# First raw-Bass version of a fused two-layer graph block: masked rank codes, mean aggregation, layer norms and decayed-neighbour product over 1024-row strips

A Trainium2 kernel in raw Bass, reviewed for correctness before it was run.

## The reference

~~~python
import numpy as np
import jax
import jax.numpy as jnp
def _softmax(x, axis=-1):
    return jax.nn.softmax(x, axis=axis)
def _gelu(x):
    return jax.nn.gelu(x, approximate=True)
def _silu(x):
    return jax.nn.silu(x)
def _sigmoid(x):
    return jax.nn.sigmoid(x)
def _layernorm(x, axis=-1, eps=1e-5):
    m = jnp.mean(x, axis=axis, keepdims=True)
    v = jnp.var(x, axis=axis, keepdims=True)
    return (x - m) / jnp.sqrt(v + eps)
def _scatter_add(tgt, idx, src, axis=0):
    return tgt.at[idx].add(src)
def _segment_sum(src, seg, n):
    return jax.ops.segment_sum(src, seg, n)
kernel_name = 'mk_adj_preln_d2_adj_64_a04720'
def setup_inputs(seed: int = 0):
    np.random.seed(seed)
    _w = jnp.asarray
    def _rec_inputs():
        import jax
        import jax.numpy as jnp
        _gk = jax.random.key(seed)
        x = -0.000929 + 1 * jax.random.normal(jax.random.fold_in(_gk, 1), (8192, 64), jnp.float32)
        _a = jax.random.bernoulli(jax.random.fold_in(_gk, 2), 0.00195312, (8192, 8192))
        _a = jnp.logical_or(_a, jnp.eye(8192, dtype=bool))
        _af = _a.astype(jnp.float32)
        _af = _af * jax.random.uniform(jax.random.fold_in(_gk, 3), (8192, 8192), jnp.float32, 0.05, 1)
        adj = _af
        return x, adj
    x, adj = _rec_inputs()
    def _L0_gnn_setup():
        import jax, jax.numpy as jnp
        import numpy as np
        N = 16384
        F = 64
        O = 64
        key = jax.random.key(seed)
        k1, k2, k3 = jax.random.split(key, 3)
        features = jax.random.normal(k1, (N, F), dtype=jnp.float32)
        adj = jax.random.uniform(k2, (N, N), dtype=jnp.float32)
        W = jax.random.normal(k3, (O, 2 * F), dtype=jnp.float32)
        return {'features': features, 'adj': adj, 'W': W}
    _L0_gnn_all = _L0_gnn_setup()
    _L0_gnn_in = {k: v for k, v in _L0_gnn_all.items() if k in ('W', )}
    del _L0_gnn_all
    def _L1_gnn_setup():
        import jax, jax.numpy as jnp
        import numpy as np
        N, D_IN, D_OUT = (8192, 64, 64)
        MAX_NEIGH = 100
        DECAY = 0.5
        key = jax.random.key(seed)
        k1, k2, k3, k4 = jax.random.split(key, 4)
        stdv = 1.0 / np.sqrt(D_OUT)
        inputs = {'input': jax.random.normal(k1, (N, D_IN), dtype=jnp.float32), 'adj': jax.random.randint(k2, (N, N), 0, 2).astype(jnp.float32), 'weight': jax.random.uniform(k3, (D_IN, D_OUT), minval=-stdv, maxval=stdv, dtype=jnp.float32), 'bias': jax.random.uniform(k4, (D_OUT,), minval=-stdv, maxval=stdv, dtype=jnp.float32)}
        return inputs
    _L1_gnn_all = _L1_gnn_setup()
    _L1_gnn_in = {k: v for k, v in _L1_gnn_all.items() if k in ('weight', 'bias', )}
    del _L1_gnn_all
    return {
        "x": x,
        "adj": adj,
        "L0_gnn_W": _L0_gnn_in["W"],
        "L1_gnn_weight": _L1_gnn_in["weight"],
        "L1_gnn_bias": _L1_gnn_in["bias"],
    }
def reference(x, adj, L0_gnn_W, L1_gnn_weight, L1_gnn_bias):
    import jax
    import jax.numpy as jnp
    def _L0_gnn_ref(features, adj, W):
        import jax, jax.numpy as jnp
        import numpy as np
        N = 16384
        F = 64
        O = 64
        deg = jnp.sum(adj, axis=1, keepdims=True)
        neigh = adj @ features / (deg + 1.0)
        data = jnp.concatenate([features, neigh], axis=-1)
        return data @ W.T
    def _L1_gnn_ref(input, adj, weight, bias):
        import jax, jax.numpy as jnp
        import numpy as np
        N, D_IN, D_OUT = (8192, 64, 64)
        MAX_NEIGH = 100
        DECAY = 0.5
        support = input @ weight
        mask = (adj != 0).astype(support.dtype)
        rank = jnp.cumsum(mask, axis=1)
        deg = rank[:, -1:]
        k = jnp.minimum(deg, float(MAX_NEIGH))
        pos = rank - (deg - k)
        w = mask * jnp.where(pos > 0, DECAY ** (k - pos), 0.0)
        out = w @ support + bias
        return out
    h = jnp.maximum(_layernorm(x, axis=-1), 0.0)
    x = x + _L0_gnn_ref(h, adj, L0_gnn_W)
    h = jnp.maximum(_layernorm(x, axis=-1), 0.0)
    x = x + _L1_gnn_ref(h, adj, L1_gnn_weight, L1_gnn_bias)
    return x
_drawn_inputs = setup_inputs
def setup_inputs(seed=0):
    import zlib
    import numpy as np
    out = dict(_drawn_inputs(seed))
    spreads = {}
    factors = {'L1_gnn_bias': 4.366}
    for name, (base, spread) in spreads.items():
        noise = np.random.default_rng([zlib.crc32(name.encode()), seed]).standard_normal(out[name].shape)
        drawn = base * np.exp(spread * noise) if base else spread * noise
        out[name] = jnp.asarray(drawn.astype(out[name].dtype))
    for name, factor in factors.items():
        out[name] = (out[name] * factor).astype(out[name].dtype)
    return out
~~~

## The kernel

A first version; none has passed the check yet.

The kernel streams the transposed adjacency once in groups of four 128-column tiles. From each group it takes the row sums, the first layer's neighbour product and, through two triangular matmuls kept in PSUM, a byte code of 100 minus the number of later neighbours. At each strip end it finishes layer one, normalises, and stores the second layer's support as a scaled fp16 high and low pair. A second pass reads the codes back, shifts them into bf16 exponents so that each one is a power of two, multiplies by the support and merges the two parts. Every engine runs its own program, all but GpSimd's with hardware loops, ordered by explicit semaphores and running counts.

~~~python
from contextlib import ExitStack
import concourse.bass as bass
from concourse import mybir
ALU = mybir.AluOpType
ACT = mybir.ActivationFunctionType
AX_X = mybir.AxisListType.X
RMAX = bass.bass_isa.ReduceOp.max
F32 = mybir.dt.float32
BF16 = mybir.dt.bfloat16
F16 = mybir.dt.float16
U8 = mybir.dt.uint8
I16 = mybir.dt.int16
P = 128
F = 64
CHUNK = 512
STRIP = 2 * CHUNK
TILES = STRIP // P
GROUP = 4
SLOTS = 4
MAX_NEIGH = 100
EPS = 1e-5
SUPPORT_SCALE = 512.0
LO_SCALE = 2048.0
CODE_UNIT = 128.0
UNSCALE = 2.0 ** (127 - MAX_NEIGH) / SUPPORT_SCALE
DVE_SHARE = 2560
def build_program(nc, x_t, adj_t, w_t, weight, bias, out_t):
    strips, groups = adj_t.shape[0], adj_t.shape[1]
    tiles = groups * GROUP
    blocks = groups // SLOTS
    assert groups % SLOTS == 0 and blocks >= 2 and strips >= 2 and tiles == strips * TILES
    chunk_tiles = tiles // 4
    codes = nc.dram_tensor("codes", (strips * groups, P, GROUP * STRIP), U8, kind="Internal").ap()
    adj_groups = adj_t.rearrange("s g p c -> (s g) p c")
    with ExitStack() as ctx:
        def sb(name, shape, dt):
            return ctx.enter_context(nc.sbuf_tensor(name, shape, dt))
        def psum(name):
            return ctx.enter_context(nc.psum_tensor(name, [P, CHUNK], F32))
        def sem(name):
            return ctx.enter_context(nc.semaphore(name))
        adj = sb("adj", [P, SLOTS, GROUP * STRIP], F32)
        mask = sb("mask", [P, 2, GROUP, STRIP], BF16)
        code = sb("code", [P, SLOTS, GROUP, STRIP], U8)
        deg_acc = sb("deg_acc", [P, GROUP * STRIP], F32)
        deg_part = sb("deg_part", [P, STRIP], F32)
        x_all = sb("x_all", [P, tiles, F], F32)
        h_all = sb("h_all", [P, tiles, F], F32)
        h_slot = sb("h_slot", [P, SLOTS, GROUP, F], F32)
        h_strip = sb("h_strip", [P, TILES, F], F32)
        support = sb("support", [P, tiles, 2 * F], F16)
        neigh_t = sb("neigh_t", [P, CHUNK], F32)
        feat_t = sb("feat_t", [F, STRIP], F32)
        t_a = sb("t_a", [P, TILES, F], F32)
        t_b = sb("t_b", [P, TILES, F], F32)
        t_c = sb("t_c", [P, TILES, F], F32)
        st = sb("st", [P, 11, 16], F32)
        ident = sb("ident", [P, P], F32)
        ones = sb("ones", [P, 1], F32)
        here = sb("here", [P, P], BF16)
        carry = sb("carry", [P, P], BF16)
        w1 = sb("w1", [F, F], F32)
        w2 = sb("w2", [P, 2, F], F32)
        wn = sb("wn", [F, F], F32)
        merge = sb("merge", [P, F], F32)
        bias_bc = sb("bias_bc", [P, F], F32)
        wm = sb("wm", [P, 8], F32)
        rank_ps = [psum("rank_a"), psum("rank_b")]
        l0_ps = psum("l0")
        deg_ps = psum("deg")
        tr_ps = ctx.enter_context(nc.psum_tensor("tr", [P, 2 * CHUNK], F32))
        agg_ps = psum("agg")
        sup_ps = psum("sup")
        lin_ps = tr_ps[:, 0:CHUNK]
        x_in = [sem(f"x_in{c}") for c in range(4)]
        par_in = sem("par_in")
        adj_in = [sem(f"adj_in{g}") for g in range(SLOTS)]
        h_in = [sem(f"h_in{g}") for g in range(SLOTS)]
        hs_in = sem("hs_in")
        code_out = [sem(f"code_out{g}") for g in range(SLOTS)]
        code_in = [sem(f"code_in{g}") for g in range(SLOTS)]
        out_done = sem("out_done")
        pool_chain = sem("pool_chain")
        consts = sem("consts")
        wmax_part = sem("wmax_part")
        wmax_all = sem("wmax_all")
        h_ready = sem("h_ready")
        mask_ready = sem("mask_ready")
        deg_added = sem("deg_added")
        rank_done = sem("rank_done")
        relu_done = sem("relu_done")
        l0_done = sem("l0_done")
        neigh_ready = sem("neigh_ready")
        deg_ready = sem("deg_ready")
        ht_ps = sem("ht_ps")
        agg_done = sem("agg_done")
        ht_ready = sem("ht_ready")
        lin_done = sem("lin_done")
        h1_ready = sem("h1_ready")
        h1t_ps = sem("h1t_ps")
        h1t_ready = sem("h1t_ready")
        sup_done = sem("sup_done")
        hi_done = sem("hi_done")
        res_ready = sem("res_ready")
        lo_done = sem("lo_done")
        var_ready = sem("var_ready")
        std_ready = sem("std_ready")
        dve_step = sem("dve_step")
        dec_dve = sem("dec_dve")
        dec_act = sem("dec_act")
        l1_done = sem("l1_done")
        o_act = sem("o_act")
        o_dve = sem("o_dve")
        fin_ps = sem("fin_ps")
        y_ready = sem("y_ready")
        feat_o = [neigh_t, deg_part[:, 0:CHUNK]]
        def mask_at(g, k):
            return mask[:, g % 2, k, :]
        block = ctx.enter_context(nc.Block())
        @block.sync
        def _(sp):
            for c in (3, 2, 1, 0):
                part = slice(c * chunk_tiles, (c + 1) * chunk_tiles)
                sp.dma_start(x_all[:, part, :], x_t[:, part, :]).then_inc(x_in[c], 16)
                if c == 3:
                    sp.dma_start(adj[:, 0, :], adj_groups[0]).then_inc(adj_in[0], 16)
            sp.dma_start(w1[:], w_t[0:F, :]).then_inc(par_in, 16)
            sp.wait_ge(consts, 1)
            sp.dma_start(w2[0:F, 0, :], w_t[F:2 * F, :]).then_inc(par_in, 16)
            sp.dma_start(w2[F:P, 1, :], w_t[F:2 * F, :]).then_inc(par_in, 16)
            sp.dma_start(wn[:], weight).then_inc(par_in, 16)
            sp.dma_start(bias_bc[:], bias.partition_broadcast(P)).then_inc(par_in, 16)
            def h_tiles(b, g):
                return h_all[:, bass.ds(tiles - GROUP - GROUP * SLOTS * b - GROUP * g, GROUP), :]
            for g in range(SLOTS):
                if g > 0:
                    sp.dma_start(adj[:, g, :], adj_groups[g]).then_inc(adj_in[g], 16)
            for g in range(SLOTS):
                sp.wait_ge(h_ready, 1 + GROUP * (g + 1) // (chunk_tiles + 1))
                sp.dma_start(h_slot[:, g], h_tiles(0, g)).then_inc(h_in[g], 16)
            sp.wait_ge(h_ready, 4)
            sp.dma_start(h_strip[:], h_all[:, 0:TILES, :]).then_inc(hs_in, 16)
            def load_block(s, b):
                for g in range(SLOTS):
                    n = s * groups + b * SLOTS + g
                    sp.wait_ge(mask_ready, n - SLOTS + 1)
                    sp.wait_ge(deg_added, n - SLOTS + 1)
                    sp.wait_ge(l0_done, n - SLOTS + 1)
                    sp.dma_start(adj[:, g, :], adj_groups[n]).then_inc(adj_in[g], 16)
                    sp.dma_start(h_slot[:, g], h_tiles(b, g)).then_inc(h_in[g], 16)
                    sp.wait_ge(relu_done, 2 * GROUP * (n - SLOTS + 1))
                    sp.dma_start(codes[n - SLOTS], code[:, g].rearrange("p k i -> p (k i)")).then_inc(code_out[g], 16)
            with sp.Fori(1, blocks) as b:
                load_block(0, b)
            with sp.Fori(1, strips) as s:
                load_block(s, 0)
                sp.wait_ge(ht_ps, s)
                sp.dma_start(h_strip[:], h_all[:, bass.ds(s * TILES, TILES), :]).then_inc(hs_in, 16)
                with sp.Fori(1, blocks) as b:
                    load_block(s, b)
            total = strips * groups
            for g in range(SLOTS):
                n = total + g
                sp.wait_ge(relu_done, 2 * GROUP * (n - SLOTS + 1))
                sp.dma_start(codes[n - SLOTS], code[:, g].rearrange("p k i -> p (k i)")).then_inc(code_out[g], 16)
            def code_slot(g):
                return adj[:, g, 0:STRIP].bitcast(U8)
            def load_codes(s, b, first):
                for g in range(SLOTS):
                    m = s * groups + b * SLOTS + g
                    if first and g == 0:
                        for q in range(SLOTS):
                            sp.wait_ge(code_out[q], 16 * blocks * (s + 1))
                    sp.wait_ge(dec_dve, m - SLOTS + 1)
                    sp.wait_ge(dec_act, m - SLOTS + 1)
                    sp.dma_start(code_slot(g), codes[s * groups + (groups - 1 - g) - b * SLOTS]).then_inc(code_in[g], 16)
            sp.wait_ge(mask_ready, total)
            sp.wait_ge(deg_added, total)
            sp.wait_ge(l0_done, total)
            for q in range(SLOTS):
                sp.wait_ge(code_out[q], 16 * blocks)
            for g in range(SLOTS):
                sp.dma_start(code_slot(g), codes[groups - 1 - g]).then_inc(code_in[g], 16)
            with sp.Fori(1, blocks) as b:
                load_codes(0, b, False)
            def store_out(s):
                sp.wait_ge(y_ready, s + 1)
                sp.dma_start(out_t[:, bass.ds(s * TILES, TILES), :], t_a[:]).then_inc(out_done, 16)
            with sp.Fori(1, strips) as s:
                load_codes(s, 0, True)
                with sp.Fori(1, blocks) as b:
                    load_codes(s, b, False)
                store_out(s - 1)
            store_out(strips - 1)
            sp.wait_ge(out_done, 16 * strips)
            for q in range(SLOTS):
                sp.wait_ge(code_out[q], 16 * blocks * strips)
        @block.gpsimd
        def _(pool):
            steps = [0]
            def link(ins):
                steps[0] += 1
                ins.then_inc(pool_chain, 1)
                pool.wait_ge(pool_chain, steps[0])
            def diagonal(t, value, base):
                link(nc.gpsimd.affine_select(out=t, in_=t, compare_op=ALU.not_equal, fill=value, base=base,
                                             pattern=[[-1, t.shape[1]]], channel_multiplier=1))
            link(nc.gpsimd.memset(w2[:], 0.0))
            link(nc.gpsimd.memset(ident[:], 0.0))
            diagonal(ident[:], 1.0, 0)
            link(nc.gpsimd.memset(ones[:], 1.0))
            link(nc.gpsimd.memset(here[:], -1.0))
            link(nc.gpsimd.affine_select(out=here[:], in_=here[:], compare_op=ALU.is_gt, fill=0.0, base=0,
                                         pattern=[[-1, P]], channel_multiplier=1))
            diagonal(here[:], float(MAX_NEIGH), 0)
            link(nc.gpsimd.memset(carry[:], -1.0))
            link(nc.gpsimd.affine_select(out=carry[:], in_=carry[:], compare_op=ALU.is_gt, fill=0.0, base=0,
                                         pattern=[[1, P]], channel_multiplier=-1))
            diagonal(carry[:], -1.0 - MAX_NEIGH, 0)
            link(nc.gpsimd.memset(merge[:], 0.0))
            diagonal(merge[:], UNSCALE, 0)
            diagonal(merge[:], UNSCALE / LO_SCALE, -F)
            nc.gpsimd.memset(wm[:], 0.0).then_inc(consts, 1)
            pool.wait_ge(wmax_part, 1)
            nc.gpsimd.partition_all_reduce(wm[:, 3:4], wm[:, 2:3], P, RMAX).then_inc(wmax_all, 1)
        @block.tensor
        def _(pe):
            def rank(s, b, g, k, first, start):
                n = s * groups + b * SLOTS + g
                step = 2 * (GROUP * n + k)
                if k == 0:
                    pe.wait_ge(mask_ready, n + 1)
                for c in range(2):
                    cols = slice(c * CHUNK, (c + 1) * CHUNK)
                    if not (first and start):
                        pe.wait_ge(relu_done, step + c - 1)
                    if not start:
                        prev = mask_at(g, k - 1) if k else mask_at(g + 1, GROUP - 1)
                        nc.tensor.matmul(rank_ps[c][:], carry[:], prev[:, cols], start=False, stop=True,
                                         skip_group_check=True)
                    nc.tensor.matmul(rank_ps[c][:], here[:], mask_at(g, k)[:, cols], start=start, stop=True,
                                     skip_group_check=True).then_inc(rank_done, 1)
            def l0(s, b, g, k, first, start):
                if k == 0:
                    pe.wait_ge(adj_in[g], 16 * (s * blocks + b + 1))
                    pe.wait_ge(h_in[g], 16 * (s * blocks + b + 1))
                if start and not first:
                    pe.wait_ge(neigh_ready, s)
                for c in range(2):
                    cols = slice(k * STRIP + c * CHUNK, k * STRIP + (c + 1) * CHUNK)
                    ins = nc.tensor.matmul(l0_ps[F * c:F * c + F, :], h_slot[:, g, GROUP - 1 - k, :],
                                           adj[:, g, cols], start=start, stop=True, skip_group_check=True)
                if k == GROUP - 1:
                    ins.then_inc(l0_done, 1)
            def end_products(s):
                pe.wait_ge(hs_in, 16 * s)
                for t in range(TILES):
                    ins = nc.tensor.transpose(tr_ps[0:F, t * P:(t + 1) * P], h_strip[:, t, :], ident[:])
                ins.then_inc(ht_ps, 1)
                pe.wait_ge(deg_ready, s)
                for t in range(TILES):
                    nc.tensor.matmul(deg_ps[:, t:t + 1], deg_part[:, t * P:(t + 1) * P], ones[:], start=True, stop=True)
                pe.wait_ge(neigh_ready, s)
                for t in range(TILES):
                    ins = nc.tensor.matmul(agg_ps[:, t * F:(t + 1) * F], neigh_t[:, (t % 4) * P:(t % 4 + 1) * P],
                                           w2[:, t // 4, :], start=True, stop=True)
                ins.then_inc(agg_done, 1)
            def end_linear(s):
                pe.wait_ge(ht_ready, s)
                for t in range(TILES):
                    ins = nc.tensor.matmul(lin_ps[:, t * F:(t + 1) * F], feat_t[:, t * P:(t + 1) * P], w1[:],
                                           start=True, stop=True)
                ins.then_inc(lin_done, 1)
            def end_h1t(s):
                pe.wait_ge(h1_ready, s)
                for t in range(TILES):
                    ins = nc.tensor.transpose(tr_ps[0:F, t * P:(t + 1) * P], t_c[:, t, :], ident[:])
                ins.then_inc(h1t_ps, 1)
            def end_support(s):
                pe.wait_ge(h1t_ready, s)
                for t in range(TILES):
                    ins = nc.tensor.matmul(sup_ps[:, t * F:(t + 1) * F], feat_t[:, t * P:(t + 1) * P], wn[:],
                                           start=True, stop=True)
                ins.then_inc(sup_done, 1)
            end_at = {(0, 1): end_products, (0, 3): end_linear, (2, 1): end_h1t, (2, 3): end_support}
            def sweep_block(s, b, first, start):
                for g in range(SLOTS):
                    for k in range(GROUP):
                        opening = start and g == 0 and k == 0
                        rank(s, b, g, k, first, opening)
                        l0(s, b, g, k, first, opening)
                        if start and not first and (g, k) in end_at:
                            end_at[g, k](s)
            pe.wait_ge(consts, 1)
            pe.wait_ge(par_in, 16 * 5)
            pe.wait_ge(wmax_all, 1)
            sweep_block(0, 0, True, True)
            with pe.Fori(1, blocks) as b:
                sweep_block(0, b, True, False)
            with pe.Fori(1, strips) as s:
                sweep_block(s, 0, False, True)
                with pe.Fori(1, blocks) as b:
                    sweep_block(s, b, False, False)
            for part in (end_products, end_linear, end_h1t, end_support):
                part(strips)
            o_ps = rank_ps
            def product_block(s, b, first, start):
                for g in range(SLOTS):
                    m = s * groups + b * SLOTS + g
                    pe.wait_ge(dec_dve, m + 1)
                    pe.wait_ge(dec_act, m + 1)
                    if start and g == 0 and not first:
                        pe.wait_ge(o_act, s)
                        pe.wait_ge(o_dve, s)
                    w = adj[:, g, 2 * STRIP:4 * STRIP].bitcast(BF16)
                    for k in reversed(range(GROUP)):
                        j = b * (SLOTS * GROUP) + g * GROUP + (GROUP - 1 - k)
                        for c in range(2):
                            ins = nc.tensor.matmul(o_ps[c][:], support[:, bass.ds(j, 1), :].rearrange("p a f -> p (a f)"),
                                                   w[:, k * STRIP + c * CHUNK:k * STRIP + (c + 1) * CHUNK],
                                                   start=start and g == 0 and k == GROUP - 1, stop=True,
                                                   skip_group_check=True)
                    ins.then_inc(l1_done, 1)
                    if start and g == 1 and not first:
                        merge_parts(s)
            def merge_parts(s):
                for t in range(TILES):
                    ins = nc.tensor.matmul(agg_ps[:, t * F:(t + 1) * F], feat_o[t // 4][:, (t % 4) * P:(t % 4 + 1) * P],
                                           merge[:], start=True, stop=True)
                ins.then_inc(fin_ps, 1)
            pe.wait_ge(lo_done, strips)
            product_block(0, 0, True, True)
            with pe.Fori(1, blocks) as b:
                product_block(0, b, True, False)
            with pe.Fori(1, strips) as s:
                product_block(s, 0, False, True)
                with pe.Fori(1, blocks) as b:
                    product_block(s, b, False, False)
            pe.wait_ge(o_act, strips)
            pe.wait_ge(o_dve, strips)
            merge_parts(strips)
        @block.scalar
        def _(act):
            def relu(s, b, g, k):
                n = s * groups + b * SLOTS + g
                step = 2 * (GROUP * n + k)
                for c in range(2):
                    act.wait_ge(rank_done, step + c + 1)
                    nc.scalar.activation(code[:, g, k, c * CHUNK:(c + 1) * CHUNK], rank_ps[c][:], ACT.Relu
                                         ).then_inc(relu_done, 1)
            def neigh_copy(s):
                act.wait_ge(l0_done, s * groups)
                nc.scalar.activation(neigh_t[:], l0_ps[:], ACT.Copy).then_inc(neigh_ready, 1)
            def ht_copy(s):
                act.wait_ge(ht_ps, s)
                nc.scalar.activation(feat_t[:], tr_ps[0:F, :], ACT.Relu).then_inc(ht_ready, 1)
            def h1t_copy(s):
                act.wait_ge(h1t_ps, s)
                nc.scalar.activation(feat_t[:], tr_ps[0:F, :], ACT.Relu).then_inc(h1t_ready, 1)
            def parts_of(s, part):
                return support[:, bass.ds((s - 1) * TILES, TILES), part * F:(part + 1) * F]
            def std(norm, count):
                act.wait_ge(var_ready, norm)
                nc.scalar.activation(st[:, 4, 0:count], st[:, 3, 0:count], ACT.Sqrt).then_inc(std_ready, 1)
            def x1_std(s):
                std(s + 4, TILES)
            def support_hi(s):
                act.wait_ge(sup_done, s)
                nc.scalar.activation(parts_of(s, 0), sup_ps[:].rearrange("p (t f) -> p t f", f=F), ACT.Copy
                                     ).then_inc(hi_done, 1)
            def support_lo(s):
                act.wait_ge(res_ready, s)
                nc.scalar.activation(parts_of(s, 1), t_b[:], ACT.Copy, scale=LO_SCALE).then_inc(lo_done, 1)
            end_at = {(0, 2): ht_copy, (1, 3): x1_std, (2, 2): h1t_copy, (3, 0): support_hi, (3, 2): support_lo}
            def sweep_block(s, b, first, start):
                if start and not first:
                    neigh_copy(s)
                for g in range(SLOTS):
                    if not (first and start):
                        act.wait_ge(code_out[g], 16 * (s * blocks + b))
                    for k in range(GROUP):
                        relu(s, b, g, k)
                        if start and not first and (g, k) in end_at:
                            end_at[g, k](s)
            for c in range(4):
                std(c + 1, chunk_tiles)
            sweep_block(0, 0, True, True)
            with act.Fori(1, blocks) as b:
                sweep_block(0, b, True, False)
            with act.Fori(1, strips) as s:
                sweep_block(s, 0, False, True)
                with act.Fori(1, blocks) as b:
                    sweep_block(s, b, False, False)
            for part in (neigh_copy, ht_copy, x1_std, h1t_copy, support_hi, support_lo):
                part(strips)
            def sums_out(s):
                act.wait_ge(l1_done, s * groups)
                nc.scalar.activation(feat_o[0][:], rank_ps[0][:], ACT.Copy).then_inc(o_act, 1)
            def decode_block(s, b, first, start):
                for g in range(SLOTS):
                    m = s * groups + b * SLOTS + g
                    act.wait_ge(code_in[g], 16 * (s * blocks + b + 1))
                    if not (first and start):
                        act.wait_ge(l1_done, m - SLOTS + 1)
                    cols = slice(DVE_SHARE, GROUP * STRIP)
                    nc.scalar.activation(adj[:, g, 2 * STRIP:4 * STRIP].bitcast(I16)[:, cols],
                                         adj[:, g, 0:STRIP].bitcast(U8)[:, cols], ACT.Copy, scale=CODE_UNIT
                                         ).then_inc(dec_act, 1)
                    if start and g == 2 and not first:
                        sums_out(s)
            decode_block(0, 0, True, True)
            with act.Fori(1, blocks) as b:
                decode_block(0, b, True, False)
            with act.Fori(1, strips) as s:
                decode_block(s, 0, False, True)
                with act.Fori(1, blocks) as b:
                    decode_block(s, b, False, False)
            sums_out(strips)
        @block.vector
        def _(dve):
            def per_tile(col, count=TILES):
                return st[:, col, 0:count].unsqueeze(2).to_broadcast([P, count, F])
            LN_STEPS = 9
            def layernorm(src, centred, squares, result, count, done, norm):
                nc.vector.tensor_reduce(st[:, 0, 0:count], src, AX_X, ALU.add).then_inc(dve_step, 1)
                dve.wait_ge(dve_step, done + 1)
                nc.vector.tensor_scalar(st[:, 1, 0:count], st[:, 0, 0:count], 1.0 / F, None, ALU.mult).then_inc(dve_step, 1)
                dve.wait_ge(dve_step, done + 2)
                nc.vector.tensor_tensor(centred, src, per_tile(1, count), ALU.subtract).then_inc(dve_step, 1)
                dve.wait_ge(dve_step, done + 3)
                nc.vector.tensor_tensor(squares, centred, centred, ALU.mult).then_inc(dve_step, 1)
                dve.wait_ge(dve_step, done + 4)
                nc.vector.tensor_reduce(st[:, 2, 0:count], squares, AX_X, ALU.add).then_inc(dve_step, 1)
                dve.wait_ge(dve_step, done + 5)
                nc.vector.tensor_scalar(st[:, 3, 0:count], st[:, 2, 0:count], 1.0 / F, EPS, ALU.mult, ALU.add
                                        ).then_inc(var_ready, 1)
                dve.wait_ge(std_ready, norm)
                nc.vector.reciprocal(st[:, 5, 0:count], st[:, 4, 0:count]).then_inc(dve_step, 1)
                dve.wait_ge(dve_step, done + 6)
                nc.vector.scalar_tensor_tensor(st[:, 6, 0:count], st[:, 3, 0:count], -0.5, st[:, 5, 0:count],
                                               ALU.mult, ALU.mult).then_inc(dve_step, 1)
                dve.wait_ge(dve_step, done + 7)
                nc.vector.tensor_tensor(st[:, 7, 0:count], st[:, 6, 0:count], st[:, 5, 0:count], ALU.mult
                                        ).then_inc(dve_step, 1)
                dve.wait_ge(dve_step, done + 8)
                nc.vector.scalar_tensor_tensor(st[:, 8, 0:count], st[:, 7, 0:count], 1.5, st[:, 5, 0:count],
                                               ALU.add, ALU.mult).then_inc(dve_step, 1)
                dve.wait_ge(dve_step, done + 9)
                return nc.vector.tensor_tensor(result, centred, per_tile(8, count), ALU.mult)
            quarter = chunk_tiles * F
            done = 0
            for c in (3, 2, 1, 0):
                part = slice(c * chunk_tiles, (c + 1) * chunk_tiles)
                tmp = [deg_acc[:, q * quarter:(q + 1) * quarter].rearrange("p (t f) -> p t f", f=F) for q in range(3)]
                dve.wait_ge(x_in[c], 16)
                layernorm(x_all[:, part, :], tmp[0], tmp[1], tmp[2], chunk_tiles, done, 4 - c).then_inc(dve_step, 1)
                done += LN_STEPS + 1
                dve.wait_ge(dve_step, done)
                nc.vector.tensor_scalar(h_all[:, part, :], tmp[2], 0.0, None, ALU.max).then_inc(h_ready, 1)
            dve.wait_ge(consts, 1)
            dve.wait_ge(par_in, 16 * 5)
            nc.vector.tensor_reduce(wm[0:F, 0:1], wn[:], AX_X, ALU.max).then_inc(dve_step, 1)
            nc.vector.tensor_reduce(wm[0:F, 1:2], wn[:], AX_X, ALU.min).then_inc(dve_step, 1)
            done += 2
            dve.wait_ge(dve_step, done)
            nc.vector.scalar_tensor_tensor(wm[0:F, 2:3], wm[0:F, 1:2], -1.0, wm[0:F, 0:1], ALU.mult, ALU.max
                                           ).then_inc(wmax_part, 1)
            dve.wait_ge(wmax_all, 1)
            nc.vector.tensor_scalar(wm[:, 4:5], wm[:, 3:4], 1e-30, None, ALU.max).then_inc(dve_step, 1)
            done += 1
            dve.wait_ge(dve_step, done)
            nc.vector.reciprocal(wm[:, 5:6], wm[:, 4:5]).then_inc(dve_step, 1)
            done += 1
            dve.wait_ge(dve_step, done)
            nc.vector.tensor_scalar(wn[:], wn[:], wm[0:F, 5:6], SUPPORT_SCALE, ALU.mult, ALU.mult).then_inc(dve_step, 1)
            nc.vector.tensor_scalar(merge[:], merge[:], wm[:, 4:5], None, ALU.mult).then_inc(dve_step, 1)
            done += 2
            dve.wait_ge(dve_step, done)
            setup_done = done
            END_STEPS = 6 + LN_STEPS + 1
            def masks(s, b, g, first, start):
                n = s * groups + b * SLOTS + g
                dve.wait_ge(adj_in[g], 16 * (s * blocks + b + 1))
                if not (first and start and g < 2):
                    dve.wait_ge(rank_done, 2 * GROUP * (n - 1) + 2)
                nc.vector.tensor_scalar(mask[:, g % 2].rearrange("p k i -> p (k i)"), adj[:, g, :], 0.0, None,
                                        ALU.not_equal).then_inc(mask_ready, 1)
            def row_sums(s, b, g, first, start):
                n = s * groups + b * SLOTS + g
                if start and g == 0:
                    if not first:
                        dve.wait_ge(deg_ready, s)
                    nc.vector.tensor_copy(deg_acc[:], adj[:, g, :]).then_inc(deg_added, 1)
                else:
                    dve.wait_ge(deg_added, n)
                    nc.vector.tensor_tensor(deg_acc[:], deg_acc[:], adj[:, g, :], ALU.add).then_inc(deg_added, 1)
            def base(s):
                return setup_done + (s - 1) * END_STEPS
            def fold(s):
                dve.wait_ge(deg_added, s * groups)
                half = GROUP * STRIP // 2
                nc.vector.tensor_tensor(deg_acc[:, 0:half], deg_acc[:, 0:half], deg_acc[:, half:], ALU.add
                                        ).then_inc(dve_step, 1)
                dve.wait_ge(dve_step, base(s) + 1)
                nc.vector.tensor_tensor(deg_part[:], deg_acc[:, 0:STRIP], deg_acc[:, STRIP:half], ALU.add
                                        ).then_inc(deg_ready, 1)
            def new_x(s):
                own = x_all[:, bass.ds((s - 1) * TILES, TILES), :]
                at = base(s)
                dve.wait_ge(lin_done, s)
                nc.vector.tensor_scalar(st[:, 9, 0:TILES], deg_ps[:, 0:TILES], 1.0, None, ALU.add).then_inc(dve_step, 1)
                dve.wait_ge(dve_step, at + 2)
                nc.vector.reciprocal(st[:, 10, 0:TILES], st[:, 9, 0:TILES]).then_inc(dve_step, 1)
                dve.wait_ge(dve_step, at + 3)
                nc.vector.tensor_tensor(t_a[:], agg_ps[:].rearrange("p (t f) -> p t f", f=F), per_tile(10), ALU.mult
                                        ).then_inc(dve_step, 1)
                dve.wait_ge(dve_step, at + 4)
                nc.vector.tensor_tensor(t_b[:], t_a[:], lin_ps.rearrange("p (t f) -> p t f", f=F), ALU.add
                                        ).then_inc(dve_step, 1)
                dve.wait_ge(dve_step, at + 5)
                nc.vector.tensor_tensor(t_a[:], t_b[:], own, ALU.add).then_inc(dve_step, 1)
                dve.wait_ge(dve_step, at + 6)
                layernorm(t_a[:], t_b[:], t_c[:], t_c[:], TILES, at + 6, s + 4).then_inc(h1_ready, 1)
                nc.vector.tensor_tensor(own, t_a[:], bias_bc[:].unsqueeze(1).to_broadcast([P, TILES, F]), ALU.add
                                        ).then_inc(dve_step, 1)
            def residue(s):
                dve.wait_ge(hi_done, s)
                nc.vector.tensor_tensor(t_b[:], sup_ps[:].rearrange("p (t f) -> p t f", f=F),
                                        support[:, bass.ds((s - 1) * TILES, TILES), 0:F], ALU.subtract
                                        ).then_inc(res_ready, 1)
            def sweep_block(s, b, first, start):
                end = start and not first
                for g in range(SLOTS):
                    masks(s, b, g, first, start)
                    if end and g == 0:
                        fold(s)
                    row_sums(s, b, g, first, start)
                    if end and g == 1:
                        new_x(s)
                    if end and g == 3:
                        residue(s)
            sweep_block(0, 0, True, True)
            with dve.Fori(1, blocks) as b:
                sweep_block(0, b, True, False)
            with dve.Fori(1, strips) as s:
                sweep_block(s, 0, False, True)
                with dve.Fori(1, blocks) as b:
                    sweep_block(s, b, False, False)
            fold(strips)
            new_x(strips)
            residue(strips)
            def sums_out(s):
                dve.wait_ge(l1_done, s * groups)
                nc.vector.tensor_copy(feat_o[1], rank_ps[1][:]).then_inc(o_dve, 1)
            def result(s, last):
                dve.wait_ge(fin_ps, s)
                nc.vector.tensor_tensor(t_a[:], agg_ps[:].rearrange("p (t f) -> p t f", f=F),
                                        x_all[:, bass.ds((s - 1) * TILES, TILES), :], ALU.add).then_inc(y_ready, 1)
            def decode_block(s, b, first, start):
                for g in range(SLOTS):
                    m = s * groups + b * SLOTS + g
                    dve.wait_ge(code_in[g], 16 * (s * blocks + b + 1))
                    if not (first and start):
                        dve.wait_ge(l1_done, m - SLOTS + 1)
                    cols = slice(0, DVE_SHARE)
                    nc.vector.tensor_scalar(adj[:, g, 2 * STRIP:4 * STRIP].bitcast(I16)[:, cols],
                                            adj[:, g, 0:STRIP].bitcast(U8)[:, cols], CODE_UNIT, None, ALU.mult
                                            ).then_inc(dec_dve, 1)
                    if start and g == 2 and not first:
                        sums_out(s)
                if start and not first:
                    result(s, False)
            decode_block(0, 0, True, True)
            with dve.Fori(1, blocks) as b:
                decode_block(0, b, True, False)
            with dve.Fori(1, strips) as s:
                decode_block(s, 0, False, True)
                with dve.Fori(1, blocks) as b:
                    decode_block(s, b, False, False)
                dve.wait_ge(out_done, 16 * s)
            sums_out(strips)
            result(strips, True)
def kernel(x, adj, L0_gnn_W, L1_gnn_weight, L1_gnn_bias):
    import numpy as np
    import concourse.bacc as bacc
    from concourse.bass_utils import run_bass_kernel_spmd
    x, adj = np.asarray(x), np.asarray(adj)
    n = x.shape[0]
    strips, tiles = n // STRIP, n // P
    adj_t = adj.reshape(strips, STRIP, tiles // GROUP, GROUP, P)[:, :, ::-1, ::-1, :]
    arrays = {
        "x_t": np.ascontiguousarray(x.reshape(tiles, P, F).transpose(1, 0, 2)),
        "adj_t": np.ascontiguousarray(adj_t.transpose(0, 2, 4, 3, 1)).reshape(strips, tiles // GROUP, P, GROUP * STRIP),
        "w_t": np.ascontiguousarray(np.asarray(L0_gnn_W).T),
        "weight": np.ascontiguousarray(L1_gnn_weight),
        "bias": np.ascontiguousarray(L1_gnn_bias),
    }
    nc = bacc.Bacc("TRN2", target_bir_lowering=False, num_devices=1)
    args = [nc.dram_tensor(k, a.shape, mybir.dt.from_np(a.dtype), kind="ExternalInput").ap() for k, a in arrays.items()]
    args.append(nc.dram_tensor("out_t", (P, tiles, F), F32, kind="ExternalOutput").ap())
    build_program(nc, *args)
    result = run_bass_kernel_spmd(nc, [arrays], core_ids=[0])
    return np.ascontiguousarray(result.results[0]["out_t"].transpose(1, 0, 2)).reshape(n, F)
~~~

## The check

The check is the build for the chip, then a run in the instruction-level simulator with its race detector on. The run must end, and the outputs must be finite and agree with the reference within bounds. The ways it can end:

A. it passes
B. a data race: two accesses to the same memory (SBUF, PSUM or DRAM) that nothing orders, a PSUM bank conflict among them
C. a semaphore race: a wait that different increments can meet, or an increment or clear that is not ordered with a wait and can change what the wait sees
D. deadlock or hang: instructions wait on each other for ever, whether the build finds the cycle, the simulator stops, or the run times out
E. NaN or inf turns up in an output or on the way
F. wrong values: finite, but they differ from the reference by more than the check allows
G. a read of memory that was never written or still holds another tile's data, or an access out of bounds
H. the build refuses the kernel: no space, an operand or instruction that the hardware rules do not allow, or a check of the builder such as low-precision accumulation
I. the chip stops the program with an error

## The review, before the run

The sizes are strips=8, tiles=64, groups=16, blocks=4, chunk_tiles=16.

**Space.** SBUF comes to about 185 KiB per partition: `adj` 64, six 16 KiB buffers, and about 25 of small ones. PSUM is exactly eight banks, with `tr` taking two.

**Rank recurrence.** `here` gives 100·mask minus later neighbours in the tile. `carry` has −1 above the diagonal and −101 on it, so adding it leaves −(tile total) on every partition. Relu then yields 100−e or 0. Times 128 as int16 this is bf16 2^(−27−e), and `UNSCALE` = 2^27/512 undoes it. Host reversal, `h_tiles`, `GROUP - 1 - k` and product index `j` agree.

**rank_ps.** Half-step τ=step+c waits `relu_done` ≥ τ−1, which is the previous tile's relu of the same bank. Relu waits `rank_done` ≥ τ+1. Safe, including strip openings.

**mask.** Group n overwrites n−2, whose last tile is still needed by the carry of n−1. `2 * GROUP * (n - 1) + 2` covers both halves of that carry.

**adj and h_slot.** A reload waits `mask_ready`, `deg_added` and `l0_done` for n−4, so all readers are covered.

**code and codes.** ACT waits `code_out[g]` before reuse, so one store per semaphore is in flight. The second pass waits 16·blocks·(s+1) on all four slots before reading DRAM.

**l0_ps.** The two halves open separate groups in one bank, on partitions 0–63 and 64–127. The Trainium skill's PSUM page makes the clear per bank and 32-partition quadrant, so neither start erases the other. The opening waits `neigh_ready`.

**tr_ps and feat_t.** The order is transpose, `ht_ready`, linear, `lin_done`, `h1_ready`, second transpose, `h1t_ready`. Each reuse is closed by one of these or by PE order. `sup_ps` reuse is closed because `h1_ready` follows the earlier `residue`.

**dve_step.** Setup is 4·10+2+1+1+2=46. One strip end is fold 1, `new_x` 5, layer norm 9, `own` 1, which matches `END_STEPS`=16. `var_ready` and `std_ready` run 4+s.

**Hang search at a strip end.** PE stops at (0,1) for `deg_ready`; DVE's `fold` precedes it and needs only earlier groups. PE (0,3) needs ACT (0,2). DVE `new_x` needs that linear product, and its `std` needs ACT (1,3), which needs only mask g=1, already made. `residue` needs ACT (3,0) and mask g=3, made just before. No cycle. SP's `ht_ps` wait comes after the loads PE needs.

**Second pass.** PE's opening waits `o_act` and `o_dve`; both copies sit after decode g=2, which needs only `l1_done` 16s−1. `merge_parts` follows product g=1, and `result` follows decode g=3. `store_out(s - 1)` is issued after all of strip s's loads, and DVE waits `out_done` only after decoding them. `t_a` is therefore free before the next `result`, and one output DMA is in flight at a time.

**Numerics.** Layer-normed rows have norm at most 8, and `wn` is scaled to at most 512, so support stays below 32768 and fits fp16. The residual times 2048 also fits. Variance uses a Newton step after Sqrt. `wm` is zeroed before the partition maximum and `w2` before its half loads. No DVE operation takes two PSUM inputs.

**Least trust.** Two places. First, some same-engine reuse rests on waiting for a later DVE instruction: `tmp[2]` is read under `h_ready`, which DVE never waits on, and the last `own` write has no direct wait before `result(strips, True)`. Later `dve_step` waits cover the first, and the `dec_dve` to `l1_done` chain covers the second, given in-order completion. Second, the product multiplies fp16 `support` by bf16 `w`. Nothing in the supplied rules forbids two different 16-bit types, but a builder check might.

Chances: A 68%, B 8%, C 3%, D 4%, E 1%, F 5%, G 2%, H 8%, I 1%.

Forecast: A

## The result

The version passed the check.

## Why

The only run shown is a full pass. The orderings below are read from the code. The slips named are not run.

**Mask buffers.** Two buffers serve every group, so group n overwrites the mask of group n−2. Unless n−1 opens a strip, the last tile of n−2 is read once more, by the two `carry` matmuls that open n−1. DVE waits `2 * GROUP * (n - 1) + 2`, which counts both column halves of the first tile of n−1. Each counted `here` matmul follows its `carry` in PE order. Without the `+ 2`, the wait could be met before those `carry` matmuls had read the old mask, which would be a race.

**Rank accumulator.** Each bank is changed in place for every tile. PE waits `relu_done` at `step + c - 1`, which is exactly the count after the previous tile's relu of half c. One less would let `carry` change the bank while ScalarE still had to read it.

**Codes.** After both matrices have been applied, each matrix position contributes −1: the diagonal gives 100 and then −101. The remaining value is minus the tile total. Relu gives integers from 0 to 100, which are exact in uint8. Multiplying by 128 as int16 puts the code in the bf16 exponent field, giving 2^(−27−e), or zero for code 0. `UNSCALE` removes the fixed part. With −100 on `carry`'s diagonal, each partition's running count would miss a neighbour at its own position in the tile, and the weights would be wrong.

**Strip end.** In DVE's order, `masks` for g=3 stands before `residue`, which waits `hi_done`. On ScalarE, `support_hi` stands after the relu at (3, 0). That relu needs PE's rank at (3, 0), which needs the mask for g=3, and that mask is already made. Had `residue` stood at the end of g=2, it would wait for `support_hi`. ScalarE would wait for a rank that needs a mask DVE had not yet reached, so the engines would hang.

**Step counts.** Setup makes 46 `dve_step` increments: 4·10, then 2, 1, 1 and 2. One strip end makes 16: one in `fold`, five in `new_x`, nine in `layernorm` and one on `own`. This equals `END_STEPS = 6 + LN_STEPS + 1`. Too small a constant would let later strips' waits pass early, and too large a one would hang.

**Shared PSUM.** The two halves of `l0_ps` open groups in one bank on partitions 0–63 and 64–127. The Trainium skill's page on PSUM gives the clearing as per bank and 32-partition quadrant, so the second `start` leaves the first sum alone. `lin_ps` lies inside `tr_ps`. The linear product waits `ht_ready`, and the second transpose waits `h1_ready`, after DVE has read it.

**Stores and reloads.** ScalarE waits `code_out[g]` before refilling a code slot, so one store per semaphore is in flight. The second pass waits all four slots at `16 * blocks * (s + 1)` before it reads that strip's codes from DRAM. `t_a` is free again because DVE waits `out_done` at `16 * s` before the next `result`.

**Range.** A layer-normed row has norm at most 8 and each scaled weight is at most 512. By Cauchy the support is at most 8·8·512 = 32768, which fits fp16. The residue is at most half an fp16 step, 8, and becomes 16384 after `LO_SCALE`.

The pass shows that the build accepts an fp16 stationary operand against a bf16 moving one. It does not show the margin to the error bounds, nor which of the waits are redundant.

## On a chip

The Trainium skill's page on ScalarE gives Sqrt a loose generation budget; the code adds a Newton step after the reciprocal, but the accuracy this leaves on silicon is not run. Nothing shown gives the chip's result for the fp16-by-bf16 product or the speed of any part.

## The review in hindsight

The forecast was right. The deciding step was the walk through the strip end, engine by engine: "`residue` needs ACT (3,0) and mask g=3, made just before. No cycle." It placed these waits against what the other engines still had to issue, and that is a place where a program of hand-ordered streams can hang.

The counts were also worked out with numbers. The 46 setup steps and the 16 per strip both agree with the code, and so does the `+ 2` in the mask wait.

The first place of least trust, DVE reuse without a direct wait, is closed as the review said, given in-order completion on DVE. Later `dve_step` counts stand behind the `tmp[2]` read. `dec_dve` followed by `l1_done` stands behind the last `own` write. The second, the mixed 16-bit operands, could not be settled from the code, and keeping 8% on H for it was fair. The pass settled it for this build. No real flaw was found in the steps that carried the forecast.

## What to carry to other kernels

In a kernel with one hand-written program per engine, write down the semaphore count after each increment for one whole loop trip and compare it with the constant added per trip. For work slipped into another loop at fixed positions, check that everything each wait needs is issued before that wait on every engine in the chain. When a buffer is used in rotation, look for a late reader such as a carry into the next group and count the wait to it. Accumulation groups that are open at once in one PSUM bank need separate 32-partition quadrants if both clear.
